# A change to a kernel

A Trainium2 kernel in raw Bass. Each change is traced through the code before it is run; then its result is given, and at the end why.

## The inputs

From the reference program:

~~~python
kernel_name = 'mk_adaln_ffn_d1_seqx_r2_ff45a4'
~~~

The reference program's inputs, by name, type and shape:

~~~text
x: float32 [32, 128, 2048]
cond_128: float32 [32, 128]
fside_S_0: float32 [128]
L0_cond_weight: float32 [128, 32, 9]
L0_cond_c_weight: float32 [128, 128]
L0_ffn_gate: float32 [8, 16]
L0_ffn_kernel: float32 [2048, 2048]
L0_ffn_bias: float32 [2048]
L0_ffn_lora_A: float32 [16, 32, 2048]
L0_ffn_lora_B: float32 [16, 2048, 32]
L0_ffn_lora_A_shared: float32 [32, 2048]
L0_ffn_lora_B_shared: float32 [2048, 32]
~~~

## The kernel

This version passes the check below. Parts that the changes do not touch are left out, as marked.

~~~python
from contextlib import ExitStack
import concourse.bass as bass
from concourse import mybir
F32 = mybir.dt.float32
F32R = mybir.dt.float32r
ALU = mybir.AluOpType
AX_X = mybir.AxisListType.X
P = 128
NS, CH, L = 32, 128, 2048
GR, TAPS = 4, 9
GC = CH // GR
S4 = 4
WIN = 16
HALF = L // 2
NCH = WIN // 2
XW = P + 2
NB, RANK, NL = 8, 32, 16
R2 = 2 * RANK
R8 = P // NL
RK = RANK // R8
NP = NS // 2
SLOTS = 11
NU = 7 * NP
NV = NS
LORA_PHASES = (1, 4, 5, 6)
AX_PHASES = (0, 1, 3, 4)
EARLY_SPLIT = {5: 0, 8: 1, 11: 2}
STAGE_AT = {2: (0,), 3: (1,), 4: (2, 3), 6: (4,), 9: (5,), 12: (6,)}
FORM_AT = {u: ((u - 1, 0), (u - 1, 1)) for u in range(1, 4)} | {u: ((u // 2 + 1, u % 2),) for u in range(4, 14)}
TAPS_OF = [(2, 1, 1, 0, 12, 0), (5, 0, 2, 0, 4, 12), (3, 2, 1, 0, 12, 4), (1, 0, 1, 4, 12, 0), (4, 3, 1, 0, 8, 8),
           (0, 3, 0, 8, 12, 0)]
GROUPS = (2, 0, 3, 1)
def build(nc, x, cond, conv_bias, conv_w, c_weight, gate, W, ffn_bias, lora_A, lora_B, lora_As, lora_Bs, out):
    def dram(name, shape, dt=F32):
        return nc.dram_tensor(name, shape, dt, kind="Internal").ap()
# ... lines 36 to 48 left out
    with ExitStack() as ctx:
        def sb(name, shape, dt=F32):
            return ctx.enter_context(nc.sbuf_tensor(name, shape, dt))
        def sem(name):
            return ctx.enter_context(nc.semaphore(name))
# ... lines 54 to 59 left out
        x_q = sb("x_q", [P, GR, S4, XW])
        x_hi = sb("x_hi", [P, GR, S4, XW], F32R)
        x_lo = sb("x_lo", [P, GR, S4, XW], F32R)
# ... lines 63 to 70 left out
        ident = sb("ident", [P, P])
# ... lines 72 to 77 left out
        ctx_bias = sb("ctx_bias", [P, 2, P])
# ... lines 79 to 81 left out
        G = sb("G", [P, NB, R8])
        acc = ctx.enter_context(nc.psum_tensor("acc", [P, 2, 2, 512], F32))
        cps = ctx.enter_context(nc.psum_tensor("cps", [P, 4, 512], F32))
# ... lines 85 to 87 left out
        T_SRC = [B11, B21, T6_d, T7_d, T4_d, T5_d, B22]
        a_in_order = a_raw[:].rearrange("p (k c r) -> p c k r", k=RK, c=NCH)
        y_buf = [y_t[:, b] for b in range(2)]
# ... lines 91 to 106 left out
        cond_raw = b_raw[0:NS, 416:544]
        bias_bc = b_raw[0:NS, 544:672]
        ctx_sum = b_raw[0:NS, 672:800]
        wpad = g[:, 6, 0:15 * GC].rearrange("p (k i) -> p k i", i=GC)
        cwT = g[:, 6, 480:608]
        condT = g[:, 6, 608:640]
        As_raw = g[0:RANK, 0:2, :].rearrange("p a n -> p (a n)")
        gate_exp = a_raw[0:NB, 0:P]
        zeros = g[:, 7, 0:512]
        la_raw = [g[:, 2 + 2 * b:4 + 2 * b, :].rearrange("p a n -> p (a n)") for b in range(2)]
        gate_pair = [buf[:].rearrange("p (b k r) -> p b k r", b=NB, k=2) for buf in (ax_prev, ax_diff)]
        mixed = [buf[:, i * 512:(i + 1) * 512] for buf in (b_raw, b_raw, st[:, 0], st[:, 1]) for i in range(2)]
        a_stage = [g[:, 6 + b].rearrange("p (q n) -> p q n", q=2 * NB) for b in range(2)]
        Bs_raw = g[:, 0, 0:512]
        Bs_out = g[:, 0, 512:1024]
        lora_B_raw = b_raw[:, 0:512]
# ... lines 123 to 128 left out
        as_raw_in = sem("as_raw_in")
# ... lines 130 to 136 left out
        amix_out = [sem("amix_out0"), sem("amix_out1")]
# ... lines 138 to 147 left out
        gcol_ready = sem("gcol_ready")
        g_ready = sem("g_ready")
        ctxt_done = sem("ctxt_done")
        ctxt_ready = sem("ctxt_ready")
        ctx_done = sem("ctx_done")
        ctx_ready = sem("ctx_ready")
        ctx_out = sem("ctx_out")
        as_done = sem("as_done")
        as_copied = sem("as_copied")
        bs_done = sem("bs_done")
        bs_copied = sem("bs_copied")
        bs_out = sem("bs_out")
        ones_zero = sem("ones_zero")
        ones_ready = sem("ones_ready")
# ... lines 162 to 179 left out
        x_in = sem("x_in")
# ... lines 181 to 184 left out
        xq_act = sem("xq_act")
        xq_dve = sem("xq_dve")
        x_hi_ready = sem("x_hi_ready")
        x_lo_ready = sem("x_lo_ready")
        cb_in = [sem("cb_in0"), sem("cb_in1")]
        conv_done = sem("conv_done")
        y_evac = sem("y_evac")
# ... lines 192 to 199 left out
        y_hi_ready = sem("y_hi_ready")
        y_lo_ready = sem("y_lo_ready")
# ... lines 202 to 237 left out
        def x_split_wait(eng, v):
            if v == 0:
                eng.wait_ge(x0_lo, GR)
            else:
                eng.wait_ge(x_lo_ready, 2 * v)
        def has_conv(u):
            return u < NU and u // NP in (0, 2)
        def conv_index(u):
            return u % NP + (NP if u // NP == 2 else 0)
        def conv_sample(v):
            return 2 * (v % NP) + v // NP
        def y_index(u):
            return u - NP if u // NP == 1 else u - 2 * NP
        def diff_index(u):
            return (NP if u // NP == 6 else 0) + u % NP
        def lora_index(u):
            return LORA_PHASES.index(u // NP) * NP + u % NP
        def ax_index(u):
            return AX_PHASES.index(u // NP) * NP + u % NP
        def final_index(u):
            return (NP if u // NP == 4 else 0) + u % NP
        def part_index(u):
            return (NP if u // NP == 3 else 0) + u % NP
        def b_index(u):
            return lora_index(u) // 2
        def in_lora(u):
            return 0 <= u < NU and u // NP in LORA_PHASES
        def in_ax(u):
            return 0 <= u < NU and u // NP in AX_PHASES
        def early(u):
            return 0 <= u < NU and u // NP in (0, 2, 3)
        block = ctx.enter_context(nc.Block())
        @block.sync
        def _(sp):
            def load_x(v):
                if v == 1:
                    sp.wait_ge(q0_act, GR)
                    sp.wait_ge(q0_dve, GR)
                else:
                    sp.wait_ge(xq_act, v - 1)
                    sp.wait_ge(xq_dve, v - 1)
                if v == NP:
                    sp.wait_ge(bias_ready, 1)
                sp.dma_start(x_raw[:], x[conv_sample(v)]).then_inc(x_in, 16)
            def load_ctx(v):
                if v >= 2:
                    sp.wait_ge(y_evac, 4 * (v - 1))
                n = conv_sample(v)
                sp.dma_start(ctx_bias[:, v % 2, :], ctx_d[n:n + 1, :].to_broadcast([P, CH])).then_inc(cb_in[v % 2], 16)
            def load_lora_A(k):
                if k >= 2:
                    sp.wait_ge(amix_done, 4)
                sp.dma_start(la_raw[k % 2], lora_A[:, k * R8:(k + 1) * R8, :]).then_inc(la_in[k], 16)
            def load_lora_B(q):
                sp.dma_start(lora_B_raw.rearrange("p (n r) -> p n r", r=RANK),
                             lora_B.rearrange("n (q p) r -> q p n r", p=P)[q]).then_inc(lb_raw_in, 16)
            def load_t(f, c):
                k = NCH * f + c
                if k >= 4:
                    sp.wait_ge(w_lo_ready, k - 3)
                if f == 2 and c == 0:
                    sp.wait_ge(form_out, 64 * NCH)
                sp.dma_start(st[:, k % 4], T_SRC[f][c]).then_inc(t_in[k % 4], 16)
            def load_a(u):
                f, b = u // NP, u % NP // 2
                if ax_index(u) >= 1:
                    sp.wait_ge(a_lo_ready, ax_index(u) // 2)
                sp.dma_start(a_raw[:], mixed_A[1 if f in (1, 4) else 0][:, b].rearrange("p k n -> p (k n)")
                             ).then_inc(a_in, 16)
            def load_y(u):
                f, p, b = u // NP, u % NP, u % 2
                if f == 1:
                    sp.wait_ge(yc_out[1], 16 * (p + 1))
                    if p < 2:
                        sp.wait_ge(form_out, 64 * NCH)
                elif f == 3 and p < 2:
                    sp.wait_ge(s2_ready, NP - 1 + p)
                elif f == 4:
                    sp.wait_ge(yc_out[1], 16 * (NP + p + 1))
                elif f == 5:
                    sp.wait_ge(s_out[0], 16 * (p + 1))
                if u - 2 >= NP and (f != 3 or p >= 2):
                    sp.wait_ge(y_lo_ready, u - 1)
                src = {1: A12_d, 3: A11_d, 4: A22_d, 5: S1_d, 6: A12_d}[f]
                sp.dma_start(y_in_buf[b], src[p]).then_inc(y_in[b], 16)
# ... lines 323 to 399 left out
            def store_mixed_A(i, h):
                sp.wait_ge(aturn_copied, 4 * i + 2 * h + 2)
                sp.dma_start(mixed_A[h][:, :, 2 * i:2 * i + 2, :].rearrange("p b k n -> p b (k n)"),
                             a_stage[h].rearrange("p (b k) n -> p b (k n)", b=NB)).then_inc(amix_out[h], 16)
            def store_part(u):
                sp.wait_ge(ax_ready, ax_index(u) + 1)
                sp.dma_start((part_1 if u // NP == 0 else part_2)[u % NP], ax[:]).then_inc(part_out, 16)
            def store_y(v):
                sp.wait_ge(y_evac, 4 * (v + 1))
                for i, dst in enumerate((A11_d, A12_d) if v < NP else (A21_d, A22_d)):
                    sp.dma_start(dst[v % NP], g[:, i]).then_inc(yc_out[i], 16)
            sp.dma_start(cw_raw, c_weight).then_inc(small_in, 16)
            sp.dma_start(cond_raw, cond).then_inc(small_in, 16)
            sp.dma_start(bias_bc, conv_bias.rearrange("(a o) -> a o", a=1).to_broadcast([NS, CH])).then_inc(small_in, 16)
            sp.dma_start(gate_sb[:], gate).then_inc(small_in, 16)
            sp.dma_start(As_raw, lora_As).then_inc(as_raw_in, 16)
            load_lora_A(0)
            load_lora_A(1)
            sp.wait_ge(ctx_ready, 1)
            sp.dma_start(ctx_d, ctx_sum).then_inc(ctx_out, 16)
            sp.wait_ge(ctx_out, 16)
            load_ctx(0)
            load_ctx(1)
            load_x(1)
            for c in range(4, NCH):
                load_t(0, c)
            store_y(0)
            load_lora_A(2)
            load_lora_A(3)
            sp.wait_ge(aturn_done, 4)
            load_lora_B(0)
            store_mixed_A(0, 0)
            store_mixed_A(0, 1)
            load_x(2)
            load_ctx(2)
            store_y(1)
            store_mixed_A(1, 0)
            load_x(3)
            store_mixed_A(1, 1)
            for h in range(2):
                sp.wait_ge(amix_out[h], 16 * 2)
            load_a(0)
            for u in range(1, NU):
                f, p = u // NP, u % NP
                pu, pf = u - 1, (u - 1) // NP
                if u >= 2 and pf in (0, 3):
                    store_part(pu)
# ... lines 447 to 449 left out
                if f == 2:
                    for i, (ready, buf, dst) in enumerate(((s1_ready, s1_buf, S1_d), (s2_ready, s2_buf, S2_d))):
                        sp.wait_ge(ready, p + 1)
                        sp.dma_start(dst[p], buf).then_inc(s_out[i], 16)
                for w in {3 * NP - 2: (), 3 * NP - 1: (3 * NP, 3 * NP + 1)}.get(u, (u + 2,)):
# ... lines 455 to 547 left out
        def _(pool):
            V = nc.gpsimd
            V.memset(ident[:], 0.0).then_inc(id_ready, 1)
            pool.wait_ge(id_ready, 1)
            V.affine_select(out=ident[:], in_=ident[:], compare_op=ALU.not_equal, fill=1.0, base=0,
                            pattern=[[-1, P]], channel_multiplier=1).then_inc(id_ready, 1)
            for j in range(NCH):
                if j == 0:
                    pool.wait_ge(amix_done, 2 * 4)
                else:
                    pool.wait_ge(form_out, 64 * j)
                for i, quarter in enumerate((B11, B12, B21, B22)):
                    V.dma_start(g[:, 2 + i], quarter[j]).then_inc(form_in, 16)
                for i, (buf, dst) in enumerate(((5, T7_d), (3, T5_d), (2, T6_d), (4, T4_d))):
                    pool.wait_ge(form_done, 4 * j + i + 1)
                    V.dma_start(dst[j], g[:, buf]).then_inc(form_out, 16)
        @block.scalar
        def _(act):
            A = nc.scalar
            def split_t(f, c):
                k = NCH * f + c
                act.wait_ge(t_in[k % 4], 16 * (k // 4 + 1))
                if f >= 2 and c < 3:
                    act.wait_ge(main_done, NP * (f - 1))
                if f >= 1 and c >= 3:
                    act.wait_ge(w_used, 5 * (f - 1) + c - 2)
                A.copy(w_hi[:, k % SLOTS], st[:, k % 4]).then_inc(w_hi_ready, 1)
            def x_rearrange_one(gr, r):
                return A.copy(x_q[r * GC:(r + 1) * GC, gr, :, 1:1 + P],
                              x_raw[gr * GC:(gr + 1) * GC, r:L:S4].rearrange("p (w j) -> p j w", j=S4))
            def x_rearrange(v):
                act.wait_ge(x_in, 16 * (v + 1))
                x_split_wait(act, v - 1)
                for gr in range(2):
                    for r in range(S4):
                        ins = x_rearrange_one(gr, r)
                ins.then_inc(xq_act, 1)
            def x_split(v):
                act.wait_ge(xq_act, v)
                act.wait_ge(xq_dve, v)
                act.wait_ge(conv_done, 4 * v)
                for i in range(2):
                    A.copy(x_hi[:, 2 * i:2 * i + 2], x_q[:, 2 * i:2 * i + 2]).then_inc(x_hi_ready, 1)
            def y_hi(u):
                f, b = u // NP, u % 2
                if u >= 2:
                    act.wait_ge(main_done, u - 1)
                    if in_ax(u - 2):
                        act.wait_ge(ax_done, ax_index(u - 2) + 1)
                if f == 0:
                    act.wait_ge(y_evac, 4 * (u + 1))
                    src = g[:, 0]
                elif f == 2:
                    act.wait_ge(s2_ready, u % NP + 1)
                    src = s2_buf
                elif f in (3, 6):
                    act.wait_ge(diff_ready, diff_index(u) + 1)
                    src = y_in_buf[b]
                else:
                    act.wait_ge(y_in[b], 16 * (y_index(u) // 2 + 1))
                    src = y_in_buf[b]
                A.copy(y_buf[b][:, :, 0, :], src.rearrange("p (k o) -> p k o", o=P)).then_inc(y_hi_ready, 1)
# ... lines 610 to 635 left out
            def rearrange_0(i, rows):
                gr = GROUPS[i]
                for r in rows:
                    ins = A.copy(x_q[r * GC:(r + 1) * GC, gr, :, 1:1 + P],
                                 x_raw[gr * GC:(gr + 1) * GC, r:L:S4].rearrange("p (w j) -> p j w", j=S4))
                return ins
            def split_0(i):
                act.wait_ge(q0_act, i + 1)
                act.wait_ge(q0_dve, i + 1)
                A.copy(x_hi[:, GROUPS[i]], x_q[:, GROUPS[i]]).then_inc(x0_hi, 1)
            def perm_lora_B(q):
                act.wait_ge(lb_raw_in, 16 * (q + 1))
                if q == 0:
                    act.wait_ge(ctx_out, 16)
                else:
                    act.wait_ge(bmix_out, 16 * q)
                A.copy(lora_B_perm.rearrange("p k (n r) -> p k n r", r=R8),
                       lora_B_raw.rearrange("p (n k r) -> p k n r", k=RK, r=R8)).then_inc(lb_perm, 1)
            def copy_turn(q):
                act.wait_ge(bt_done, q + 1)
                A.copy(b_turn, cps[:, 0, :]).then_inc(bt_ready, 1)
            def copy_mixed_A(n):
                act.wait_ge(amix_done, n + 1)
                if n == 0:
                    act.wait_ge(ctxt_done, 1)
                elif n == 1:
                    act.wait_ge(ctx_out, 16)
                elif n < 4:
                    act.wait_ge(aturn_done, n - 1)
                elif n == 4:
                    act.wait_ge(w_lo_ready, NCH)
                A.copy(mixed[n].rearrange("p (t w) -> p t w", t=4),
                       acc[:, 1, n % 2, :].rearrange("p (w t) -> p t w", t=4)).then_inc(amix_copied, 1)
# ... lines 669 to 680 left out
            for d in range(3):
                act.wait_ge(cwt_done, d + 1)
                A.copy(cw_hi[:, :, 2 - d].rearrange("p g (s o) -> p s g o", s=S4),
                       cps[:, d, :].rearrange("p (s g o) -> p s g o", s=S4, g=GR)).then_inc(cw_hi_ready, 1)
            act.wait_ge(x_in, 16)
            act.wait_ge(edge_zero, 2)
            rearrange_0(0, (3,)).then_inc(q0_act, 1)
# ... lines 688 to 691 left out
            rearrange_0(2, (3,)).then_inc(q0_act, 1)
            split_0(2)
            rearrange_0(3, (2, 3)).then_inc(q0_act, 1)
            split_0(3)
            for c in range(4):
                split_t(0, c)
            copy_mixed_A(0)
            copy_mixed_A(1)
            y_hi(0)
            act.wait_ge(x_in, 16 * 2)
            x_split_wait(act, 0)
            x_rearrange_one(0, 0)
            copy_mixed_A(2)
            x_rearrange_one(0, 1)
            copy_mixed_A(3)
            x_rearrange_one(0, 2)
            split_t(0, 4)
            x_rearrange_one(0, 3)
            split_t(0, 5)
            x_rearrange_one(1, 0)
            split_t(0, 6)
            x_rearrange_one(1, 1)
            split_t(0, 7)
            x_rearrange_one(1, 2)
            x_rearrange_one(1, 3).then_inc(xq_act, 1)
            x_split(1)
            perm_lora_B(0)
            copy_mixed_A(4)
            x_rearrange(2)
            copy_mixed_A(5)
            x_split(2)
            y_hi(1)
            copy_mixed_A(6)
            copy_mixed_A(7)
            copy_turn(0)
            for u in range(1, NU):
                f, p = u // NP, u % NP
                pu, pf = u - 1, (u - 1) // NP
                if pf == 0:
                    act.wait_ge(main_done, u)
                    if pu >= 2:
                        act.wait_ge(stage_out[pu % 2], 16 * (pu // 2))
                    else:
                        act.wait_ge(amix_out[pu % 2], 16 * 2)
                    A.copy(stage[pu % 2], acc_flat[pu % 2]).then_inc(evac_act, 1)
                if in_lora(pu) and pu % 2 == 0:
                    b_split(pu)
# ... lines 739 to 788 left out
        def _(dve):
            V = nc.vector
            def split_t(f, c):
                k = NCH * f + c
                dve.wait_ge(w_hi_ready, k + 1)
                V.tensor_tensor(w_lo[:, k % SLOTS], st[:, k % 4], w_hi[:, k % SLOTS].bitcast(F32), ALU.subtract
                                ).then_inc(w_lo_ready, 1)
            def x_rearrange(v):
                dve.wait_ge(x_in, 16 * (v + 1))
                x_split_wait(dve, v - 1)
                for gr in range(2, GR):
                    for r in range(S4):
                        ins = V.tensor_copy(x_q[r * GC:(r + 1) * GC, gr, :, 1:1 + P],
                                            x_raw[gr * GC:(gr + 1) * GC, r:L:S4].rearrange("p (w j) -> p j w", j=S4))
                ins.then_inc(xq_dve, 1)
            def x_split(v):
                for i in range(2):
                    dve.wait_ge(x_hi_ready, 2 * (v - 1) + i + 1)
                    V.tensor_tensor(x_lo[:, 2 * i:2 * i + 2], x_q[:, 2 * i:2 * i + 2],
                                    x_hi[:, 2 * i:2 * i + 2].bitcast(F32), ALU.subtract).then_inc(x_lo_ready, 1)
            def y_group(v, i):
                gr = GROUPS[i]
                dve.wait_ge(conv_done, 4 * v + i + 1)
                V.tensor_tensor(y_conv[:, :, gr * GC:(gr + 1) * GC], cps[:, gr, :].rearrange("p (t o) -> p t o", o=GC),
                                ctx_bias[:, v % 2, gr * GC:(gr + 1) * GC].unsqueeze(1).to_broadcast([P, WIN, GC]),
                                ALU.add).then_inc(y_evac, 1)
            def y_evacuate(v):
                dve.wait_ge(cb_in[v % 2], 16 * (v // 2 + 1))
                if v >= 1:
                    if v == NP:
                        dve.wait_ge(bs_out, 64)
                    for i in range(2):
                        dve.wait_ge(yc_out[i], 16 * v)
                    if v <= NP:
                        dve.wait_ge(y_lo_ready, v)
                    else:
                        dve.wait_ge(s1_ready, v - NP)
                for i in range(GR):
                    y_group(v, i)
            def sums(u):
                p = u % NP
                dve.wait_ge(y_evac, 4 * (NP + p + 1))
                if p >= 1:
                    dve.wait_ge(s_out[0], 16 * p)
# ... lines 833 to 843 left out
            def difference(u):
                b = u % 2
                dve.wait_ge(y_in[b], 16 * (y_index(u) // 2 + 1))
                dve.wait_ge(other_in[b], 16 * (diff_index(u) // 2 + 1))
                V.tensor_tensor(y_in_buf[b], y_in_buf[b], other[b], ALU.subtract).then_inc(diff_ready, 1)
# ... lines 849 to 858 left out
            def y_lo(u):
                f, b = u // NP, u % 2
                src = g[:, 0] if f == 0 else s2_buf if f == 2 else y_in_buf[b]
                dve.wait_ge(y_hi_ready, u + 1)
                V.tensor_tensor(y_buf[b][:, :, 1, :], src.rearrange("p (k o) -> p k o", o=P),
                                y_buf[b][:, :, 0, :].bitcast(F32), ALU.subtract).then_inc(y_lo_ready, 1)
# ... lines 865 to 874 left out
            def b_split(u):
                dve.wait_ge(b_hi_ready, b_index(u) + 1)
                V.tensor_tensor(b_two[0:R2, :], b_raw[0:R2, :], b_hi[0:R2, :].bitcast(F32), ALU.subtract
                                ).then_inc(b_lo_ready, 1)
# ... lines 879 to 897 left out
            def sum_ax(u):
# ... lines 899 to 919 left out
                if f == 4:
                    dve.wait_ge(ax_ready, a + 1)
                    dve.wait_ge(ax1_in, 16 * (p + 1))
                    V.tensor_tensor(ax_diff[:], ax_diff[:], ax[:], ALU.subtract).then_inc(axd_ready, 1)
            V.memset(zeros, 0.0).then_inc(zeros_ready, 1)
            V.memset(wpad, 0.0).then_inc(wpad_zero, 1)
            V.memset(x_q[:, :, :, 0:1], 0.0).then_inc(edge_zero, 1)
            V.memset(x_q[:, :, :, XW - 1:XW], 0.0).then_inc(edge_zero, 1)
            for buf in (ax_prev, ax_diff):
                V.memset(buf[:], 0.0).then_inc(gpair_zero, 1)
            dve.wait_ge(conv_w_in, 16)
            dve.wait_ge(wpad_zero, 1)
            V.tensor_copy(wpad[:, 3:3 + TAPS, :], wraw).then_inc(wpad_ready, 1)
            dve.wait_ge(id_ready, 2)
            V.tensor_reduce(rep[:], ident[:].rearrange("p (a r) -> p r a", r=R8), AX_X, ALU.add).then_inc(rep_ready, 1)
            for d in range(3):
                dve.wait_ge(cw_hi_ready, d + 1)
                V.tensor_tensor(cw_lo[:, :, 2 - d].rearrange("p g (s o) -> p s g o", s=S4),
                                cps[:, d, :].rearrange("p (s g o) -> p s g o", s=S4, g=GR),
                                cw_hi[:, :, 2 - d].bitcast(F32).rearrange("p g (s o) -> p s g o", s=S4), ALU.subtract
                                ).then_inc(cw_lo_ready, 1)
            def rearrange_0(i, rows):
                gr = GROUPS[i]
                for r in rows:
                    ins = V.tensor_copy(x_q[r * GC:(r + 1) * GC, gr, :, 1:1 + P],
                                        x_raw[gr * GC:(gr + 1) * GC, r:L:S4].rearrange("p (w j) -> p j w", j=S4))
                ins.then_inc(q0_dve, 1)
            def split_0(i):
                gr = GROUPS[i]
                dve.wait_ge(x0_hi, i + 1)
                V.tensor_tensor(x_lo[:, gr], x_q[:, gr], x_hi[:, gr].bitcast(F32), ALU.subtract).then_inc(x0_lo, 1)
            def copy_turned_A(n):
                i, j = divmod(n, 4)
                h, c0 = j // 2, j % 2 * 4
                dve.wait_ge(aturn_done, n + 1)
                if i == 1 and j % 2 == 0:
                    dve.wait_ge(amix_out[h], 16)
                V.tensor_copy(a_stage[h][:, :, c0 * R8:(c0 + 4) * R8].rearrange("p q (c r) -> p q c r", c=4),
                              cps[:, GROUPS[j], :].rearrange("p (c q r) -> p q c r", c=4, r=R8)).then_inc(aturn_copied, 1)
            def copy_mixed_B(q):
                dve.wait_ge(bmix_done, q + 1)
                V.tensor_copy(b_stage, cps[0:NB * R8, 1, :]).then_inc(bmix_copied, 1)
            dve.wait_ge(x_in, 16)
            rearrange_0(0, (0, 1, 2))
            rearrange_0(1, (0, 1))
            split_0(0)
            dve.wait_ge(ctxt_done, 1)
            V.tensor_copy(cwT, acc[:, 0, 0, 0:CH]).then_inc(ctxt_ready, 1)
            V.tensor_copy(condT, acc[:, 0, 0, CH:CH + NS]).then_inc(ctxt_ready, 1)
            V.tensor_copy(gate_exp.rearrange("b (n r) -> b n r", r=R8),
                          gate_sb[:].unsqueeze(2).to_broadcast([NB, NL, R8])).then_inc(gexp_ready, 1)
            split_0(1)
            rearrange_0(2, (0, 1, 2))
            rearrange_0(3, (0, 1))
            split_0(2)
            dve.wait_ge(ctx_done, 1)
            V.tensor_tensor(ctx_sum, acc[0:NS, 1, 0, 0:CH], bias_bc, ALU.add).then_inc(ctx_ready, 1)
            dve.wait_ge(gcol_done, 1)
            V.tensor_copy(gate_col[:], acc[:, 0, 1, 0:NB]).then_inc(gcol_ready, 1)
            split_0(3)
            dve.wait_ge(gcol_ready, 1)
            dve.wait_ge(rep_ready, 1)
            dve.wait_ge(gpair_zero, 2)
            for i, dst in enumerate((G[:], gate_pair[0][:, :, 0, :], gate_pair[1][:, :, 1, :])):
                V.tensor_tensor(dst, gate_col[:].unsqueeze(2).to_broadcast([P, NB, R8]),
                                rep[:].unsqueeze(1).to_broadcast([P, NB, R8]), ALU.mult).then_inc(g_ready, 1)
            for c in range(4):
                split_t(0, c)
            dve.wait_ge(as_done, 1)
            V.tensor_copy(as_sb[:].rearrange("p h k r -> p (h k r)"), acc[:, 1, 1, :]).then_inc(as_copied, 1)
            dve.wait_ge(cb_in[0], 16)
            for i in range(GR):
                y_group(0, i)
            y_lo(0)
            copy_turned_A(0)
            copy_turned_A(1)
            split_t(0, 4)
            copy_turned_A(2)
            split_t(0, 5)
            copy_turned_A(3)
            split_t(0, 6)
            split_t(0, 7)
            x_rearrange(1)
            x_split(1)
            V.memset(ax_tmp[R2:P, 0:P], 0.0).then_inc(ones_zero, 1)
            V.memset(ax_tmp[R2:P, P:2 * P], 1.0).then_inc(ones_zero, 1)
            dve.wait_ge(ones_zero, 2)
            V.tensor_copy(b_two[R2:P, :], ax_tmp[R2:P, 0:1].to_broadcast([R2, HALF])).then_inc(btwo_zero, 1)
            for j in range(2):
                V.tensor_copy(ax_hl[R2:P, j, 1, :], ax_tmp[R2:P, 0:P]).then_inc(ones_zero, 1)
            V.tensor_copy(axd_hl[R2:P, 1, :], ax_tmp[R2:P, 0:P])
            dve.wait_ge(ones_zero, 4)
            for j in range(2):
                for row in (R2, R2 + RANK):
                    ins = V.tensor_copy(ax_hl[row:row + 1, j, 1, :], ax_tmp[row:row + 1, P:2 * P])
                ins.then_inc(ones_ready, 1)
            x_rearrange(2)
            y_evacuate(1)
            copy_turned_A(4)
            x_split(2)
            copy_turned_A(5)
            y_lo(1)
            copy_turned_A(6)
            copy_turned_A(7)
            copy_mixed_B(0)
            for u in range(1, NU):
                f, p = u // NP, u % NP
                pu, pf = u - 1, (u - 1) // NP
                if u + 1 < NU and (u + 1) // NP in (3, 6):
# ... lines 1029 to 1085 left out
            pre_add(NU - 1)
            evac(NU - 1)
        @block.tensor
        def _(pe):
            T = nc.tensor
            def conv(v):
                t = 0
                for i, gr in enumerate(GROUPS):
                    if v == 0:
                        pe.wait_ge(x0_lo, i + 1)
                        if i == 0:
                            pe.wait_ge(cw_lo_ready, 3)
                    elif i == 0:
                        pe.wait_ge(x_lo_ready, 2 * v)
                        pe.wait_ge(y_evac, 4 * v)
                        if v == NP:
                            pe.wait_ge(bs_copied, 1)
                    if v < NP:
                        if v in (1, 2):
                            pe.wait_ge(aturn_copied, 4 * (v - 1) + i + 1)
                        if i == 1 and v >= 2:
                            pe.wait_ge(bt_ready, v - 1)
                        if i == 0 and v >= 3:
                            pe.wait_ge(ax_ready, v - 1)
                        if i == 3 and v >= 2:
                            pe.wait_ge(bmix_copied, v - 1)
                    elif v in (NP, NP + 1) and i == 0:
                        pe.wait_ge(ax_ready, NP + v - 1)
                    if v == 0 and i == 1:
                        pe.wait_ge(as_raw_in, 16)
                    n = 0
                    for _, row, col, k0, k1, t0 in TAPS_OF:
                        for xs, ws in ((x_hi, 0), (x_hi, 1), (x_lo, 0)):
                            ins = T.matmul(cps[:, gr, t0 * GC:(t0 + k1 - k0) * GC], xs[:, gr, row, col:col + P],
                                           cw_strip[ws][:, gr, k0 * GC:k1 * GC], start=(n == 0), stop=(n == 17))
                            n += 1
                        if v == 0 and 1 <= i and t < WIN:
                            turned = T.transpose(acc[:, 1, 1, t * RANK:(t + 1) * RANK], As_raw[:, t:L:WIN],
                                                 ident[0:RANK, 0:RANK])
                            t += 1
                            if t == WIN:
                                turned.then_inc(as_done, 1)
                    ins.then_inc(conv_done, 1)
                    if v == 0 and i == 0:
                        pe.wait_ge(ctxt_ready, 2)
                        T.matmul(acc[0:NS, 1, 0, 0:CH], condT, cwT, start=True, stop=True).then_inc(ctx_done, 1)
                        pe.wait_ge(gexp_ready, 1)
                        T.matmul(acc[:, 0, 1, 0:NB], gate_exp, ident[0:NB, 0:NB], start=True, stop=True
                                 ).then_inc(gcol_done, 1)
            def lora(u):
                n, b = lora_index(u), u % 2
                f, p = u // NP, u % NP
                pe.wait_ge(b_lo_ready, n // 2 + 1)
                pe.wait_ge(bias_ready, 1 if f in (1, 4) else 2)
                if f in (1, 4):
                    pe.wait_ge(ax_lo_ready, final_index(u) + 1)
                else:
                    pe.wait_ge(axs_in[b], 16 * ((u - 5 * NP) // 2 + 1))
                for part, moving in ((0, b_hi), (1, b_two)):
                    for m in range(2):
                        ins = T.matmul(acc[:, b, m, :], ax_hl[:, b, part, :], moving[:, m * 512:(m + 1) * 512],
                                       start=False, stop=(part == 1))
                ins.then_inc(lora_done, 1)
            def ax_part(u):
                a, b = ax_index(u), u % 2
# ... lines 1151 to 1175 left out
            def mix_A(n):
                i, j = divmod(n, 4)
                if n == 0:
                    pe.wait_ge(g_ready, 3)
                    pe.wait_ge(ctx_ready, 1)
                if n >= 2:
                    pe.wait_ge(amix_copied, n - 1)
                if n == 1:
                    pe.wait_ge(as_copied, 1)
                for k in range(2):
                    pe.wait_ge(la_in[2 * i + k], 16)
                    ins = T.matmul(acc[:, 1, n % 2, :], (ax_prev, ax_diff)[k][:],
                                   la_raw[k].rearrange("p (w t) -> p w t", t=WIN)[:, :, 4 * j:4 * j + 4],
                                   start=(k == 0), stop=(k == 1))
                ins.then_inc(amix_done, 1)
            def turn_A(n):
                i, j = divmod(n, 4)
                pe.wait_ge(amix_copied, n + 1)
                pe.wait_ge(y_evac, n + 1)
                for t in range(4):
                    ins = T.transpose(cps[:, GROUPS[j], t * P:(t + 1) * P], mixed[n][:, t * P:(t + 1) * P], ident[:])
                ins.then_inc(aturn_done, 1)
            def keep_warm(n):
                for _ in range(n):
                    T.matmul(acc[:, 1, 1, :], zeros[:, 0:P], zeros, start=True, stop=True)
            def product(u):
                f, p, b = u // NP, u % NP, u % 2
                pe.wait_ge(y_lo_ready, u + 1)
                if u == 1:
                    pe.wait_ge(amix_copied, 2 * 4)
                if u >= 2:
                    if u - 2 < NP:
                        pe.wait_ge(evac_act, u - 1)
                    else:
                        pe.wait_ge(evac_dve, u - 1 - NP)
                for c in range(NCH):
                    k = NCH * f + c
                    if p == 0:
                        pe.wait_ge(w_lo_ready, k + 1)
                    for part, wt in ((0, w_hi), (0, w_lo), (1, w_hi)):
                        for m in range(2):
                            ins = T.matmul(acc[:, b, m, :], y_buf[b][:, c, part, :],
                                           wt[:, k % SLOTS, m * 512:(m + 1) * 512],
                                           start=(c == 0 and part == 0 and wt is w_hi),
                                           stop=(c == NCH - 1 and part == 1 and f not in LORA_PHASES))
                    if c == NCH - 1:
                        ins.then_inc(main_done, 1)
                    elif p == NP - 1 and c < 5 and f + 1 < 7:
                        ins.then_inc(w_used, 1)
                    if c == 2 and in_lora(u - 1):
                        lora(u - 1)
                    if u == 1 and c == 2:
                        ax_part(0)
                    if f in AX_PHASES and (u == 1 and c == 5 or u >= 2 and c == 3):
                        ax_part(u)
                    if c == 4 and 1 <= u < NP:
                        turn_lora_B(u)
                    if c == 5 and u == NP - 1:
                        pe.wait_ge(bs_raw_in, 16)
                        for k4 in range(4):
                            ins = T.transpose(cps[:, 3, k4 * P:(k4 + 1) * P], Bs_raw[:, k4 * P:(k4 + 1) * P], ident[:])
                        ins.then_inc(bs_done, 1)
# ... lines 1238 to 1242 left out
            for d in range(3):
                for s in range(S4):
                    k0 = (4 * d + 3 - s) * GC
                    ins = T.transpose(cps[:, d, s * P:(s + 1) * P], wp[:, k0:k0 + P], ident[:])
                ins.then_inc(cwt_done, 1)
            keep_warm(3)
            pe.wait_ge(small_in, 16 * 4)
            T.transpose(acc[:, 0, 0, 0:CH], cw_raw, ident[:])
            T.transpose(acc[:, 0, 0, CH:CH + NS], cond_raw, ident[0:NS, 0:NS]).then_inc(ctxt_done, 1)
            keep_warm(2)
            conv(0)
            mix_A(0)
            for n in range(1, 4):
                mix_A(n)
                turn_A(n - 1)
            turn_A(3)
            pe.wait_ge(gcol_ready, 1)
            product(0)
            mix_A(4)
            conv(1)
            for n in range(5, 8):
                mix_A(n)
                turn_A(n - 1)
            turn_A(7)
            turn_lora_B(0)
            mix_B(0)
# ... lines 1269 to 1275 left out
INPUTS = ["x", "cond_128", "fside_S_0", "L0_cond_weight", "L0_cond_c_weight", "L0_ffn_gate", "L0_ffn_kernel",
          "L0_ffn_bias", "L0_ffn_lora_A", "L0_ffn_lora_B", "L0_ffn_lora_A_shared", "L0_ffn_lora_B_shared"]
def kernel(**inputs):
# ... lines 1279 to 1283 left out
    for name in INPUTS:
        a = np.ascontiguousarray(inputs[name])
        arrays[f"in_{name}"] = a
        aps.append(nc.dram_tensor(f"in_{name}", a.shape, mybir.dt.from_np(a.dtype), kind="ExternalInput").ap())
    out = nc.dram_tensor("out", (NS, CH, L), F32, kind="ExternalOutput").ap()
# ... lines 1289 to 1292 left out
~~~

## The check

Each version is built for the chip and then run in the instruction-level simulator with its race detector on. The run must end, and the outputs must be finite and agree with the reference within bounds. A version can fail by a data race, a semaphore race, a deadlock, NaN or inf, wrong values, a read of memory that it has not written, or a refusal by the build. The simulator fills memory that was never written with NaN and refuses most reads of bytes that still belong to an earlier tile. The race detector takes semaphore waits and drains, with what follows from them, as order. Queue order serves between TensorE's matmuls and transposes, except in the row-tile case below; on another engine it does not order a compute instruction's write after an earlier compute instruction's read, whatever the distance. It also counts as data races, when nothing orders them, two engines on one PSUM bank and 32-partition quadrant, reads included; two matmuls from different row tiles of one tiling mode into one bank and quadrant; and two Pool instructions in which different Q7 cores both read or both write the same 16 partitions, the cores being counted from each operand's start partition. A wait on an engine's compute instruction covers its earlier compute instructions. Most reads of SBUF or PSUM bytes last written under another tensor's name are refused, padding included.

## Change 1, to the kernel above

~~~diff
--- before.py
+++ after.py
@@ -26,7 +26,7 @@
 AX_PHASES = (0, 1, 3, 4)
 EARLY_SPLIT = {5: 0, 8: 1, 11: 2}
 STAGE_AT = {2: (0,), 3: (1,), 4: (2, 3), 6: (4,), 9: (5,), 12: (6,)}
-FORM_AT = {u: ((u - 1, 0), (u - 1, 1)) for u in range(1, 4)} | {u: ((u // 2 + 1, u % 2),) for u in range(4, 14)}
+FORM_AT = {u: ((u - 2, 0), (u - 2, 1)) for u in range(2, 6)} | {u: ((u // 2 + 1, u % 2),) for u in range(6, 14)}
 TAPS_OF = [(2, 1, 1, 0, 12, 0), (5, 0, 2, 0, 4, 12), (3, 2, 1, 0, 12, 4), (1, 0, 1, 4, 12, 0), (4, 3, 1, 0, 8, 8),
            (0, 3, 0, 8, 12, 0)]
 GROUPS = (2, 0, 3, 1)
@@ -110,9 +110,10 @@
         wpad = g[:, 6, 0:15 * GC].rearrange("p (k i) -> p k i", i=GC)
         cwT = g[:, 6, 480:608]
         condT = g[:, 6, 608:640]
-        As_raw = g[0:RANK, 0:2, :].rearrange("p a n -> p (a n)")
+        As_raw = g[0:RANK, 4:6, :].rearrange("p a n -> p (a n)")
         gate_exp = a_raw[0:NB, 0:P]
         zeros = g[:, 7, 0:512]
+        one_row = [g[0:NS, 6, 640 + v * P:640 + (v + 1) * P] for v in range(2)]
         la_raw = [g[:, 2 + 2 * b:4 + 2 * b, :].rearrange("p a n -> p (a n)") for b in range(2)]
         gate_pair = [buf[:].rearrange("p (b k r) -> p b k r", b=NB, k=2) for buf in (ax_prev, ax_diff)]
         mixed = [buf[:, i * 512:(i + 1) * 512] for buf in (b_raw, b_raw, st[:, 0], st[:, 1]) for i in range(2)]
@@ -152,6 +153,10 @@
         ctx_done = sem("ctx_done")
         ctx_ready = sem("ctx_ready")
         ctx_out = sem("ctx_out")
+        rows_ready = sem("rows_ready")
+        ctx_spread = sem("ctx_spread")
+        y0_hi = sem("y0_hi")
+        y0_lo = sem("y0_lo")
         as_done = sem("as_done")
         as_copied = sem("as_copied")
         bs_done = sem("bs_done")
@@ -285,7 +290,9 @@
                 n = conv_sample(v)
                 sp.dma_start(ctx_bias[:, v % 2, :], ctx_d[n:n + 1, :].to_broadcast([P, CH])).then_inc(cb_in[v % 2], 16)
             def load_lora_A(k):
-                if k >= 2:
+                if k == 1:
+                    sp.wait_ge(as_done, 1)
+                elif k >= 2:
                     sp.wait_ge(amix_done, 4)
                 sp.dma_start(la_raw[k % 2], lora_A[:, k * R8:(k + 1) * R8, :]).then_inc(la_in[k], 16)
             def load_lora_B(q):
@@ -302,6 +309,8 @@
                 f, b = u // NP, u % NP // 2
                 if ax_index(u) >= 1:
                     sp.wait_ge(a_lo_ready, ax_index(u) // 2)
+                if f in (0, 1) and b == 0:
+                    sp.wait_ge(amix_out[f], 16 * 2)
                 sp.dma_start(a_raw[:], mixed_A[1 if f in (1, 4) else 0][:, b].rearrange("p k n -> p (k n)")
                              ).then_inc(a_in, 16)
             def load_y(u):
@@ -413,31 +422,29 @@
             sp.dma_start(bias_bc, conv_bias.rearrange("(a o) -> a o", a=1).to_broadcast([NS, CH])).then_inc(small_in, 16)
             sp.dma_start(gate_sb[:], gate).then_inc(small_in, 16)
             sp.dma_start(As_raw, lora_As).then_inc(as_raw_in, 16)
-            load_lora_A(0)
-            load_lora_A(1)
             sp.wait_ge(ctx_ready, 1)
             sp.dma_start(ctx_d, ctx_sum).then_inc(ctx_out, 16)
+            load_x(1)
+            load_t(0, 4)
+            load_t(0, 5)
+            load_lora_A(0)
+            load_t(0, 6)
+            load_t(0, 7)
+            load_lora_A(1)
+            store_y(0)
+            load_x(2)
             sp.wait_ge(ctx_out, 16)
-            load_ctx(0)
-            load_ctx(1)
-            load_x(1)
-            for c in range(4, NCH):
-                load_t(0, c)
-            store_y(0)
+            load_ctx(2)
+            store_mixed_A(0, 0)
             load_lora_A(2)
             load_lora_A(3)
+            store_mixed_A(0, 1)
             sp.wait_ge(aturn_done, 4)
             load_lora_B(0)
-            store_mixed_A(0, 0)
-            store_mixed_A(0, 1)
-            load_x(2)
-            load_ctx(2)
+            load_x(3)
             store_y(1)
             store_mixed_A(1, 0)
-            load_x(3)
             store_mixed_A(1, 1)
-            for h in range(2):
-                sp.wait_ge(amix_out[h], 16 * 2)
             load_a(0)
             for u in range(1, NU):
                 f, p = u // NP, u % NP
@@ -554,6 +561,7 @@
             for j in range(NCH):
                 if j == 0:
                     pool.wait_ge(amix_done, 2 * 4)
+                    pool.wait_ge(x_in, 16 * 4)
                 else:
                     pool.wait_ge(form_out, 64 * j)
                 for i, quarter in enumerate((B11, B12, B21, B22)):
@@ -582,12 +590,14 @@
                     for r in range(S4):
                         ins = x_rearrange_one(gr, r)
                 ins.then_inc(xq_act, 1)
+            def x_split_half(i):
+                A.copy(x_hi[:, 2 * i:2 * i + 2], x_q[:, 2 * i:2 * i + 2]).then_inc(x_hi_ready, 1)
             def x_split(v):
                 act.wait_ge(xq_act, v)
                 act.wait_ge(xq_dve, v)
                 act.wait_ge(conv_done, 4 * v)
                 for i in range(2):
-                    A.copy(x_hi[:, 2 * i:2 * i + 2], x_q[:, 2 * i:2 * i + 2]).then_inc(x_hi_ready, 1)
+                    x_split_half(i)
             def y_hi(u):
                 f, b = u // NP, u % 2
                 if u >= 2:
@@ -695,34 +705,45 @@
             split_0(3)
             for c in range(4):
                 split_t(0, c)
-            copy_mixed_A(0)
-            copy_mixed_A(1)
-            y_hi(0)
+            act.wait_ge(y_evac, 4)
+            for h, ready in enumerate((y0_hi, y_hi_ready)):
+                A.copy(y_buf[0][:, 4 * h:4 * h + 4, 0, :], g[:, 0, h * 512:(h + 1) * 512].rearrange("p (k o) -> p k o", o=P)
+                       ).then_inc(ready, 1)
             act.wait_ge(x_in, 16 * 2)
             x_split_wait(act, 0)
             x_rearrange_one(0, 0)
-            copy_mixed_A(2)
             x_rearrange_one(0, 1)
-            copy_mixed_A(3)
+            split_t(0, 4)
             x_rearrange_one(0, 2)
-            split_t(0, 4)
+            split_t(0, 5)
             x_rearrange_one(0, 3)
-            split_t(0, 5)
             x_rearrange_one(1, 0)
             split_t(0, 6)
             x_rearrange_one(1, 1)
             split_t(0, 7)
             x_rearrange_one(1, 2)
+            copy_mixed_A(0)
             x_rearrange_one(1, 3).then_inc(xq_act, 1)
-            x_split(1)
+            copy_mixed_A(1)
+            act.wait_ge(xq_act, 1)
+            act.wait_ge(xq_dve, 1)
+            act.wait_ge(conv_done, 4)
+            x_split_half(0)
+            copy_mixed_A(2)
+            x_split_half(1)
+            copy_mixed_A(3)
+            x_rearrange(2)
+            copy_mixed_A(4)
+            act.wait_ge(xq_act, 2)
+            act.wait_ge(xq_dve, 2)
+            act.wait_ge(conv_done, 4 * 2)
+            x_split_half(0)
+            copy_mixed_A(5)
+            x_split_half(1)
+            copy_mixed_A(6)
+            y_hi(1)
+            copy_mixed_A(7)
             perm_lora_B(0)
-            copy_mixed_A(4)
-            x_rearrange(2)
-            copy_mixed_A(5)
-            x_split(2)
-            y_hi(1)
-            copy_mixed_A(6)
-            copy_mixed_A(7)
             copy_turn(0)
             for u in range(1, NU):
                 f, p = u // NP, u % NP
@@ -801,11 +822,13 @@
                         ins = V.tensor_copy(x_q[r * GC:(r + 1) * GC, gr, :, 1:1 + P],
                                             x_raw[gr * GC:(gr + 1) * GC, r:L:S4].rearrange("p (w j) -> p j w", j=S4))
                 ins.then_inc(xq_dve, 1)
+            def x_split_half(v, i):
+                dve.wait_ge(x_hi_ready, 2 * (v - 1) + i + 1)
+                V.tensor_tensor(x_lo[:, 2 * i:2 * i + 2], x_q[:, 2 * i:2 * i + 2],
+                                x_hi[:, 2 * i:2 * i + 2].bitcast(F32), ALU.subtract).then_inc(x_lo_ready, 1)
             def x_split(v):
                 for i in range(2):
-                    dve.wait_ge(x_hi_ready, 2 * (v - 1) + i + 1)
-                    V.tensor_tensor(x_lo[:, 2 * i:2 * i + 2], x_q[:, 2 * i:2 * i + 2],
-                                    x_hi[:, 2 * i:2 * i + 2].bitcast(F32), ALU.subtract).then_inc(x_lo_ready, 1)
+                    x_split_half(v, i)
             def y_group(v, i):
                 gr = GROUPS[i]
                 dve.wait_ge(conv_done, 4 * v + i + 1)
@@ -813,7 +836,8 @@
                                 ctx_bias[:, v % 2, gr * GC:(gr + 1) * GC].unsqueeze(1).to_broadcast([P, WIN, GC]),
                                 ALU.add).then_inc(y_evac, 1)
             def y_evacuate(v):
-                dve.wait_ge(cb_in[v % 2], 16 * (v // 2 + 1))
+                if v >= 2:
+                    dve.wait_ge(cb_in[v % 2], 16 * (v // 2))
                 if v >= 1:
                     if v == NP:
                         dve.wait_ge(bs_out, 64)
@@ -931,6 +955,9 @@
             dve.wait_ge(wpad_zero, 1)
             V.tensor_copy(wpad[:, 3:3 + TAPS, :], wraw).then_inc(wpad_ready, 1)
             dve.wait_ge(id_ready, 2)
+            for v in range(2):
+                n = conv_sample(v)
+                V.tensor_copy(one_row[v], ident[0:NS, n:n + 1].to_broadcast([NS, P])).then_inc(rows_ready, 1)
             V.tensor_reduce(rep[:], ident[:].rearrange("p (a r) -> p r a", r=R8), AX_X, ALU.add).then_inc(rep_ready, 1)
             for d in range(3):
                 dve.wait_ge(cw_hi_ready, d + 1)
@@ -970,37 +997,44 @@
                           gate_sb[:].unsqueeze(2).to_broadcast([NB, NL, R8])).then_inc(gexp_ready, 1)
             split_0(1)
             rearrange_0(2, (0, 1, 2))
+            dve.wait_ge(ctx_done, 1)
+            V.tensor_tensor(ctx_sum, acc[0:NS, 1, 0, 0:CH], bias_bc, ALU.add).then_inc(ctx_ready, 1)
             rearrange_0(3, (0, 1))
             split_0(2)
-            dve.wait_ge(ctx_done, 1)
-            V.tensor_tensor(ctx_sum, acc[0:NS, 1, 0, 0:CH], bias_bc, ALU.add).then_inc(ctx_ready, 1)
+            dve.wait_ge(ctx_spread, 1)
+            V.tensor_copy(ctx_bias[:].rearrange("p v o -> p (v o)"), acc[:, 0, 0, 256:512])
+            y_group(0, 0)
+            split_0(3)
+            y_group(0, 1)
+            split_t(0, 0)
+            y_group(0, 2)
+            y_group(0, 3)
+            split_t(0, 1)
+            for h, (ready, done) in enumerate(((y0_hi, y0_lo), (y_hi_ready, y_lo_ready))):
+                dve.wait_ge(ready, 1)
+                V.tensor_tensor(y_buf[0][:, 4 * h:4 * h + 4, 1, :],
+                                g[:, 0, h * 512:(h + 1) * 512].rearrange("p (k o) -> p k o", o=P),
+                                y_buf[0][:, 4 * h:4 * h + 4, 0, :].bitcast(F32), ALU.subtract).then_inc(done, 1)
+            for c in range(2, 7):
+                split_t(0, c)
             dve.wait_ge(gcol_done, 1)
             V.tensor_copy(gate_col[:], acc[:, 0, 1, 0:NB]).then_inc(gcol_ready, 1)
-            split_0(3)
             dve.wait_ge(gcol_ready, 1)
             dve.wait_ge(rep_ready, 1)
             dve.wait_ge(gpair_zero, 2)
             for i, dst in enumerate((G[:], gate_pair[0][:, :, 0, :], gate_pair[1][:, :, 1, :])):
                 V.tensor_tensor(dst, gate_col[:].unsqueeze(2).to_broadcast([P, NB, R8]),
                                 rep[:].unsqueeze(1).to_broadcast([P, NB, R8]), ALU.mult).then_inc(g_ready, 1)
-            for c in range(4):
-                split_t(0, c)
+            split_t(0, 7)
             dve.wait_ge(as_done, 1)
             V.tensor_copy(as_sb[:].rearrange("p h k r -> p (h k r)"), acc[:, 1, 1, :]).then_inc(as_copied, 1)
-            dve.wait_ge(cb_in[0], 16)
-            for i in range(GR):
-                y_group(0, i)
-            y_lo(0)
+            x_rearrange(1)
             copy_turned_A(0)
+            x_split_half(1, 0)
             copy_turned_A(1)
-            split_t(0, 4)
+            x_split_half(1, 1)
             copy_turned_A(2)
-            split_t(0, 5)
             copy_turned_A(3)
-            split_t(0, 6)
-            split_t(0, 7)
-            x_rearrange(1)
-            x_split(1)
             V.memset(ax_tmp[R2:P, 0:P], 0.0).then_inc(ones_zero, 1)
             V.memset(ax_tmp[R2:P, P:2 * P], 1.0).then_inc(ones_zero, 1)
             dve.wait_ge(ones_zero, 2)
@@ -1016,10 +1050,11 @@
             x_rearrange(2)
             y_evacuate(1)
             copy_turned_A(4)
-            x_split(2)
+            x_split_half(2, 0)
             copy_turned_A(5)
+            x_split_half(2, 1)
+            copy_turned_A(6)
             y_lo(1)
-            copy_turned_A(6)
             copy_turned_A(7)
             copy_mixed_B(0)
             for u in range(1, NU):
@@ -1089,7 +1124,6 @@
         def _(pe):
             T = nc.tensor
             def conv(v):
-                t = 0
                 for i, gr in enumerate(GROUPS):
                     if v == 0:
                         pe.wait_ge(x0_lo, i + 1)
@@ -1111,20 +1145,12 @@
                             pe.wait_ge(bmix_copied, v - 1)
                     elif v in (NP, NP + 1) and i == 0:
                         pe.wait_ge(ax_ready, NP + v - 1)
-                    if v == 0 and i == 1:
-                        pe.wait_ge(as_raw_in, 16)
                     n = 0
                     for _, row, col, k0, k1, t0 in TAPS_OF:
                         for xs, ws in ((x_hi, 0), (x_hi, 1), (x_lo, 0)):
                             ins = T.matmul(cps[:, gr, t0 * GC:(t0 + k1 - k0) * GC], xs[:, gr, row, col:col + P],
                                            cw_strip[ws][:, gr, k0 * GC:k1 * GC], start=(n == 0), stop=(n == 17))
                             n += 1
-                        if v == 0 and 1 <= i and t < WIN:
-                            turned = T.transpose(acc[:, 1, 1, t * RANK:(t + 1) * RANK], As_raw[:, t:L:WIN],
-                                                 ident[0:RANK, 0:RANK])
-                            t += 1
-                            if t == WIN:
-                                turned.then_inc(as_done, 1)
                     ins.then_inc(conv_done, 1)
                     if v == 0 and i == 0:
                         pe.wait_ge(ctxt_ready, 2)
@@ -1132,6 +1158,13 @@
                         pe.wait_ge(gexp_ready, 1)
                         T.matmul(acc[:, 0, 1, 0:NB], gate_exp, ident[0:NB, 0:NB], start=True, stop=True
                                  ).then_inc(gcol_done, 1)
+                    if v == 0 and i == 1:
+                        pe.wait_ge(rows_ready, 2)
+                        pe.wait_ge(ctx_ready, 1)
+                        for j in range(2):
+                            ins = T.matmul(acc[:, 0, 0, 256 + j * CH:256 + (j + 1) * CH], one_row[j], ctx_sum,
+                                           start=True, stop=True)
+                        ins.then_inc(ctx_spread, 1)
             def lora(u):
                 n, b = lora_index(u), u % 2
                 f, p = u // NP, u % NP
@@ -1195,12 +1228,20 @@
                 for t in range(4):
                     ins = T.transpose(cps[:, GROUPS[j], t * P:(t + 1) * P], mixed[n][:, t * P:(t + 1) * P], ident[:])
                 ins.then_inc(aturn_done, 1)
+            def turn_shared_A():
+                pe.wait_ge(as_raw_in, 16)
+                for t in range(WIN):
+                    ins = T.transpose(acc[:, 1, 1, t * RANK:(t + 1) * RANK], As_raw[:, t:L:WIN], ident[0:RANK, 0:RANK])
+                ins.then_inc(as_done, 1)
             def keep_warm(n):
                 for _ in range(n):
-                    T.matmul(acc[:, 1, 1, :], zeros[:, 0:P], zeros, start=True, stop=True)
+                    T.matmul(acc[:, 1, 0, :], zeros[:, 0:P], zeros, start=True, stop=True)
             def product(u):
                 f, p, b = u // NP, u % NP, u % 2
-                pe.wait_ge(y_lo_ready, u + 1)
+                if u == 0:
+                    pe.wait_ge(y0_lo, 1)
+                else:
+                    pe.wait_ge(y_lo_ready, u + 1)
                 if u == 1:
                     pe.wait_ge(amix_copied, 2 * 4)
                 if u >= 2:
@@ -1210,6 +1251,8 @@
                         pe.wait_ge(evac_dve, u - 1 - NP)
                 for c in range(NCH):
                     k = NCH * f + c
+                    if u == 0 and c == 4:
+                        pe.wait_ge(y_lo_ready, 1)
                     if p == 0:
                         pe.wait_ge(w_lo_ready, k + 1)
                     for part, wt in ((0, w_hi), (0, w_lo), (1, w_hi)):
@@ -1251,15 +1294,16 @@
             T.transpose(acc[:, 0, 0, CH:CH + NS], cond_raw, ident[0:NS, 0:NS]).then_inc(ctxt_done, 1)
             keep_warm(2)
             conv(0)
+            turn_shared_A()
+            keep_warm(1)
+            product(0)
             mix_A(0)
             for n in range(1, 4):
                 mix_A(n)
                 turn_A(n - 1)
             turn_A(3)
-            pe.wait_ge(gcol_ready, 1)
-            product(0)
+            conv(1)
             mix_A(4)
-            conv(1)
             for n in range(5, 8):
                 mix_A(n)
                 turn_A(n - 1)
~~~

### Trace

1. Hunks, in the diff's order:
- FORM_AT: forms start at u=2.
- `As_raw` moves to `g[0:32, 4:6]`. `one_row` is new at `g[0:32, 6, 640:896]`.
- New semaphores are `rows_ready`, `ctx_spread`, `y0_hi` and `y0_lo`.
- SP: `load_lora_A(1)` waits `as_done`, `load_a` takes the `amix_out` waits, the startup loads are reordered, and `load_ctx(0)` and `load_ctx(1)` go.
- Pool: a wait on `x_in` 64 is added.
- ACT: `x_split_half`, `y_hi(0)` in two halves, mixed copies moved later.
- DVE: `x_split_half`, `y_evacuate` waits `cb_in` only from v=2, `one_row` is built, `ctx_bias` is filled from `acc[:, 0, 0, 256:512]`, y(0) and its halves come early, and the gate_col copy comes later.
- PE: shared-A transposes leave `conv(0)` for `turn_shared_A`, spread matmuls are added, `keep_warm` moves to `acc[:, 1, 0]`, `product(0)` moves before `mix_A(0)`, `pe.wait_ge(gcol_ready, 1)` is removed, and `conv(1)` comes before `mix_A(4)`.

2. FORM_AT: u=2..5 give (0,0),(0,1) through (3,0),(3,1), and u=6..13 give `u // 2 + 1` = 4..7. The old table covered 0..2 at u=1..3 and 3..7 at u=4..13. Both cover 0..7, two halves each. The body of `form` is left out.

3. `As_raw` and `la_raw[1]` share `g[:, 4:6]`. Does the lora_A load overwrite the matrix before the transposes read it? `load_lora_A(1)` does `sp.wait_ge(as_done, 1)`, and `as_done` is on the last of the 16 transposes. That closes it. Moving away from `g[:, 0:2]` also frees `g[:, 0]` for the early y(0).

4. `one_row`: columns 640..895 of `g[:, 6]` lie beyond wpad (0..479), cwT (480..607) and condT (608..639). `id_ready` 2 precedes the copy, and `rows_ready` 2 precedes the matmul. Operands `[32,128]` and `[32,128]` both start at partition 0, giving `[128,128]`, which is legal. `ctx_sum` is covered by `ctx_ready`.

5. Spread matmuls write `acc[:, 0, 0, 256:512]`. DVE's earlier reads of that bank (cwT, condT) are covered by `pe.wait_ge(ctxt_ready, 2)`. The second `start=True` clears bits and not data, as the Trainium skill's PSUM page states, so the first half stays. DVE waits `ctx_spread` before copying. The later `product(0)` write into that bank waits `y0_lo`, which is later on DVE than the copy, so that bank is ordered.

6. The copy `V.tensor_copy(ctx_bias[:]...)` carries no `then_inc`. The next instruction, `y_group(0, 0)`, waits only `conv_done` 1 and reads `ctx_bias[:, 0, ...]` on the same engine. Is the read ordered after the write? `conv_done` 1 comes from PE's first conv group, which precedes the spread; it says nothing of the copy. The skill's Vector page says that the pipeline flush does not make a same-engine read after write safe without a semaphore. This is a suspected data race, left standing.

7. `keep_warm` on `acc[:, 1, 0]`: the call after `turn_shared_A` overwrites the bank that `ctx_sum` was read from. PE waited `ctx_ready` 1 in `conv(0)`, i=1, before that, so it closes. `acc[:, 1, 1]` then holds the turned shared A until `as_copied`, which `mix_A(1)` waits for.

8. The removed `gcol_ready` wait. In `conv(0)`, i=0, PE writes `T.matmul(acc[:, 0, 1, 0:NB], gate_exp, ...)` and signals `gcol_done`. DVE reads it by `V.tensor_copy(gate_col[:], acc[:, 0, 1, 0:NB]).then_inc(gcol_ready, 1)`. `product(0)` has b=0 and for m=1 writes `acc[:, 0, 1, :]`, the same bank and all its quadrants, columns 0..7 included. Which wait now orders that write after the read?

9. PE's stream before that write is `conv(0)`, `turn_shared_A` (wait `as_raw_in`), `keep_warm(1)`, then `product(0)`. Its first waits are `y0_lo` 1 and `w_lo_ready` 1. No other wait precedes the c=0 matmuls, which go to m=0 and m=1.

10. DVE's stream is: the y groups with `split_t(0, 0)` and `split_t(0, 1)` between them, then the first half (`y0_lo`), the second half (`y_lo_ready`), `split_t` for c=2..6, and only then `dve.wait_ge(gcol_done, 1)` and the gate_col copy. So `y0_lo` and `w_lo_ready` 1 are both met before the read is issued. At c=1 the wait is `w_lo_ready` 2, at c=4 it is `y_lo_ready` 1, and at c=6 it is `w_lo_ready` 7; all are still before the read. Only c=7, `w_lo_ready` 8 from `split_t(0, 7)`, lies after it.

11. The later `mix_A(0)` waits `g_ready` 3, but PE reaches it after all of `product(0)`, so it does not help. The c=0, m=1 matmul with `start` set therefore overwrites `acc[:, 0, 1, 0:8]` with no order against DVE's read. In the natural schedule gate_col would also take product partials, and PE may be writing the bank while DVE reads it.

12. Could the run stop before that? SP: `load_x(1)` needs the four q0 counts, `load_t(0, 4)` and `load_t(0, 5)` need `w_lo_ready` 1 and 2, and `load_t(0, 6)` and `load_t(0, 7)` need 3 and 4. DVE issues splits 0..3 without needing those loads. ACT's `split_t(0, 4)` waits `t_in[0]` 32, which that load raises. `ctx_spread` needs conv groups 0 and 1, so `x0_lo` 2, and `split_0(1)` precedes. No cycle lies before `product(0)`.

13. Later reordering: `conv(1)` needs `x_lo_ready` 2 and `aturn_copied` 1..4. DVE interleaves `x_split_half(1, 0)`, copy 1, `x_split_half(1, 1)`, copies 2 and 3, while `turn_A(3)` is before `conv(1)`. That proceeds. `load_a` at f=0 waits `amix_out[0]` 32, and at f=1, b=0 waits `amix_out[1]` 32, matching the mixed_A that it reads. `cb_in[v % 2]` counts 16 at v=2, which fits the two removed loads.

14. Forecast: the fault met on every schedule is the unordered pair of `product(0)` writing `acc[:, 0, 1]` and the gate_col read, freed by deleting `pe.wait_ge(gcol_ready, 1)`. The unsignalled `ctx_bias` copy read by `y_group(0, 0)` is a second candidate of the same kind, earlier in time. Wrong values would follow, but the detector should report a data race first.

Verdict before the run: it fails with a data race (chance of passing: 3 in 100).

### Result

The version failed with a data race.

~~~text
RaceCondition: Single-core race (core 0)
READ(ctx_bias) without proper synchronization with prior op WRITE(ctx_bias) which is DVE instruction #31, but this READ is only synchronized with DVE instructions through #27.
Prior Instruction I-4207 : DVE TensorCopy wait:S[ctx_spread]>=1 out=[dt.float32@ctx_bias_set:[[256, 128], [1, 256]]] in=[dt.float32@acc_set+256:[[2048, 128], [1, 256]]] 
Current Instruction I-4209 : DVE TensorTensor wait:S[conv_done]>=1 out=[dt.float32@g_set+64:[[8192, 128], [128, 16], [1, 32]]] in=[dt.float32@cps_set+1024:[[2048, 128], [1, 512]], dt.float32@ctx_bias_set+64:[[256, 128], [0, 16], [1, 32]]] op=AluOpType.add  update:S[y_evac]++1
~~~

## Trying a fix

Step 6 found it: DVE write #31 is the unsignalled `ctx_bias` copy (I-4207); I-4209, `y_group(0, 0)`, is covered only through #27. The copy needs its own semaphore, awaited. Steps 8 to 11's `gate_col` read is mended too, placed before `y0_lo`, keeping `product(0)` early.

~~~diff
--- before.py
+++ after.py
@@ -156,4 +156,5 @@
         rows_ready = sem("rows_ready")
         ctx_spread = sem("ctx_spread")
+        spread_copied = sem("spread_copied")
         y0_hi = sem("y0_hi")
         y0_lo = sem("y0_lo")
@@ -1002,6 +1003,9 @@
             rearrange_0(3, (0, 1))
             split_0(2)
+            dve.wait_ge(gcol_done, 1)
+            V.tensor_copy(gate_col[:], acc[:, 0, 1, 0:NB]).then_inc(gcol_ready, 1)
             dve.wait_ge(ctx_spread, 1)
-            V.tensor_copy(ctx_bias[:].rearrange("p v o -> p (v o)"), acc[:, 0, 0, 256:512])
+            V.tensor_copy(ctx_bias[:].rearrange("p v o -> p (v o)"), acc[:, 0, 0, 256:512]).then_inc(spread_copied, 1)
+            dve.wait_ge(spread_copied, 1)
             y_group(0, 0)
             split_0(3)
@@ -1018,6 +1022,4 @@
             for c in range(2, 7):
                 split_t(0, c)
-            dve.wait_ge(gcol_done, 1)
-            V.tensor_copy(gate_col[:], acc[:, 0, 1, 0:NB]).then_inc(gcol_ready, 1)
             dve.wait_ge(gcol_ready, 1)
             dve.wait_ge(rep_ready, 1)
~~~

`spread_copied` 1 orders every later read of `ctx_bias` on DVE after the copy. The moved read of `acc[:, 0, 1]` precedes the `y0_lo` increment, so `product(0)` writes after it. No cycle arises: `gcol_done` needs only `gexp_ready`, raised earlier, and the first conv group. One semaphore is added. The remaining risk is the left-out form body and later loop lines, whose order against the shifted `FORM_AT` cannot be traced. Chance of passing: 80 in 100.

The patched version passed the check.

The run confirms that the patched version passes; it was not run on a chip. The patch cures both pairs, though neither move was tested alone. It gives up the late place of the `gate_col` read; a PE wait on `gcol_ready` before `product(0)` would also serve. The forecast's "needs only `gexp_ready`" is false: PE also passes `pe.wait_ge(ctxt_ready, 2)` before that matmul, and DVE raises that earlier too.

## Why change 1 failed

The deciding rule is on the Trainium skill's VectorE page: the drain does not make a same-engine read after write safe, and stale reads were measured on trn2 with no semaphore between two consecutive DVE ops. Before the change the bytes came by DMA, and `dve.wait_ge(cb_in[0], 16)` stood before the y groups; the change dropped both. Here the ops are consecutive, but the add reads columns 64 to 95 of the 256 that the copy writes, not the tail that the page measured as stale; whether a chip would return stale bias here is not shown.

For the `gate_col` pair the rule is that a write must be ordered after the other engine's read, as by a wait on a count raised by that read or by a later compute instruction of its engine. A wait on an engine's compute instruction covers its earlier compute instructions, so `y0_lo` serves once the read stands before it on DVE.

The trace in hindsight. Step 6 decided it: it named the unsignalled copy, the `conv_done` 1 wait and the skill's rule. Steps 8 to 11 are a second fault, which the failing run did not reach and so does not show; by the printed code it is real, and the patched version does not have it. Step 14 is false in ranking that pair as "the fault met on every schedule" and the copy as "a second candidate": the message names the `ctx_bias` pair, which step 14 itself calls "earlier in time". Step 10 slips in placing `split_t(0, 1)` between the y groups: it follows the last of them, which changes nothing in the argument.

To carry over. When a change replaces a DMA fill, whose semaphore the reader waited on, by a copy on the reading Vector engine, check that the next reader is ordered after the copy by a drain, by a wait on the semaphore of the copy or of a later compute instruction of that engine, or by what follows from these. The same holds for any Vector write that a later Vector instruction reads; the wait may also be on another engine that has itself waited for the write, as `x0_hi` from ACT serves for `x_q` in this kernel.
